# A change to a kernel

A Trainium2 kernel in Tile for eight cores. Each change is traced through the code before it is run; then its result is given, and at the end why.

## The inputs

From the reference program:

~~~python
kernel_name = 'mk_decoder_postln_d1_seqx_r4_565eb8'
~~~

The reference program's inputs, by name, type and shape, before any split over the cores:

~~~text
x: bfloat16 [8, 512, 256]
ctx_1024: bfloat16 [8, 512, 256]
L0_attn_Wq: bfloat16 [256, 256]
L0_attn_bq: bfloat16 [256]
L0_attn_Wk: bfloat16 [256, 64]
L0_attn_bk: bfloat16 [64]
L0_attn_Wv: bfloat16 [256, 64]
L0_attn_bv: bfloat16 [64]
L0_attn_Wo: bfloat16 [256, 256]
L0_attn_bo: bfloat16 [256]
L0_xattn_W_Q: bfloat16 [16, 256, 64]
L0_xattn_W_K: bfloat16 [16, 256, 64]
L0_xattn_W_V: bfloat16 [16, 256, 64]
L0_xattn_W_O: bfloat16 [16, 64, 256]
L0_xattn_b_Q: bfloat16 [16, 64]
L0_xattn_b_K: bfloat16 [16, 64]
L0_xattn_b_V: bfloat16 [16, 64]
L0_xattn_b_O: bfloat16 [256]
L0_ffn_gate_w: bfloat16 [256, 64]
L0_ffn_shared_gate_w: bfloat16 [256, 1]
L0_ffn_shared_gate_up_w: bfloat16 [256, 1024]
L0_ffn_shared_down_w: bfloat16 [512, 256]
L0_ffn_expert_gate_up_w: bfloat16 [64, 256, 256]
L0_ffn_expert_down_w: bfloat16 [64, 128, 256]
~~~

## The kernel

This version passes the check below. Parts that the changes do not touch are left out, as marked.

~~~python
import numpy as np
import concourse.bass as bass
from concourse import mybir
from concourse.libnrt import PhysicalAddress
from concourse.replica_groups import get_dma_mask_from_physical, logical_to_physical_core_id
BF = mybir.dt.bfloat16
F32 = mybir.dt.float32
I32 = mybir.dt.int32
FP = mybir.dt.float16
AF = mybir.ActivationFunctionType
ALU = mybir.AluOpType
AX = mybir.AxisListType.X
GROUPS = [list(range(8))]
MAGIC = 12582912.0
_ALL = ("core_a", "core_b", "hbm")
DUMP = None
def input_shard_spec():
    return {
        "x": (_ALL, None, None),
        "ctx_1024": (_ALL, None, None),
        "L0_ffn_expert_gate_up_w": (_ALL, None, None),
        "L0_ffn_expert_down_w": (_ALL, None, None),
    }
def to_first(logical, rank):
    me = logical_to_physical_core_id(logical, 0)
    there = logical_to_physical_core_id(logical - logical % 8 + rank, 0)
    return there, get_dma_mask_from_physical(me, there)
def _constants():
# ... lines 29 to 37 left out
    dmask = (p[:, None] % 8 == np.arange(8)[None, :]).astype(np.float32)
# ... lines 39 to 41 left out
    pcol = p[:, None].astype(np.float32)
    parts = dict(ident=ident, neg4k=neg4k, negge=negge, ones=ones, dmask=dmask, lomask=lomask,
                 iolo=np.broadcast_to(iolo, (128, 128)), iohi=np.broadcast_to(iohi, (128, 64)))
    parts32 = dict(reset=reset.reshape(128, 256), e128=np.broadcast_to(e128, (128, 256)), own=own, pcol=pcol,
                   ident=ident)
    return parts, parts32
def kernel(tc, ins, outs):
    nc = tc.nc
    import ml_dtypes
    from contextlib import ExitStack
    V, S, G, T, SY = nc.vector, nc.scalar, nc.gpsimd, nc.tensor, nc.sync
    out = outs[0]
    I = lambda n: ins[n]
    with ExitStack() as es:
        cp = es.enter_context(tc.tile_pool(name="const", bufs=1))
        wk = es.enter_context(tc.tile_pool(name="work", bufs=2))
        att = ExitStack()
        apool = att.enter_context(tc.tile_pool(name="attn", bufs=1))
        cur = {"p": apool}
        keep = {"wS", "sgl", "x2r", "x2b", "x2T", "gw", "sgu", "sdn", "egu", "edn", "zeros", "nhalf", "k16", "k32", "io", "eps", "dmf"}
        pp = att.enter_context(tc.tile_pool(name="probs", bufs=6))
        ps = es.enter_context(tc.tile_pool(name="ps_s", bufs=2, space=bass.MemoryType.PSUM))
        pa = es.enter_context(tc.tile_pool(name="ps_a", bufs=2, space=bass.MemoryType.PSUM))
        pm = es.enter_context(tc.tile_pool(name="ps_m", bufs=2, space=bass.MemoryType.PSUM))
        dr = es.enter_context(tc.tile_pool(name="dram", bufs=1, space=bass.MemoryType.DRAM))
        def ct(name, shape, dt=BF):
            return (cp if name in keep else cur["p"]).tile(shape, dt, name=name)
        def load(name, shape, src, dt=BF, eng=None):
            t = ct(name, shape, dt)
            (eng or SY).dma_start(out=t[:], in_=src)
            return t
        def dump(name, ap):
            if DUMP is not None:
                DUMP(nc, name, ap)
# ... lines 76 to 86 left out
        S.dma_start(out=k16[:, 0:128], in_=d16[:, 0:128])
# ... lines 88 to 90 left out
        V.memset(warm[:], 0.0)
        S.activation(out=warm[:], in_=warm[:], func=AF.Exp)
        wq = load("wq", [128, 2, 256], I("L0_attn_Wq")[:, :].rearrange("(a p) n -> p a n", p=128))
        wkk = load("wkk", [128, 2, 64], I("L0_attn_Wk")[:, :].rearrange("(a p) n -> p a n", p=128), eng=S)
        wv = load("wv", [128, 2, 64], I("L0_attn_Wv")[:, :].rearrange("(a p) n -> p a n", p=128), eng=S)
        K16, o = {}, 0
        for k, v in c16.items():
            K16[k] = k16[:, o:o + v.shape[1]]
            o += v.shape[1]
        K32, o = {}, 0
        for k, v in c32.items():
            K32[k] = k32[:, o:o + v.shape[1]]
            o += v.shape[1]
        ident = K16["ident"]
        br = ct("br", [32, 128])
        G.memset(br[:], 0.0)
        G.dma_start(out=br[0:4, :].rearrange("g (h c) -> g h c", c=32)[:, :, 0:16],
                    in_=I("L0_attn_bq")[:].rearrange("(h g d) -> g h d", h=4, g=4))
        G.dma_start(out=br[4:5, :].rearrange("g (h c) -> g h c", c=32)[:, :, 0:16],
                    in_=I("L0_attn_bk")[:].rearrange("(g h d) -> g h d", g=1, h=4))
# ... lines 111 to 119 left out
        KT = ct("KT", [128, 16, 512])
        S.dma_start(out=br2[0:8, :], in_=I("L0_xattn_b_Q")[:, :].rearrange("(a b) e -> a (b e)", b=2))
        S.dma_start(out=br2[8:16, :], in_=I("L0_xattn_b_K")[:, :].rearrange("(a b) e -> a (b e)", b=2))
        c_sb = load("c_sb", [128, 4, 256], I("ctx_1024")[:, :, :].rearrange("o (i p) h -> p (o i) h", p=128))
        bo = load("bo", [128, 256], I("L0_attn_bo")[:].partition_broadcast(128), eng=G)
        WK = ct("WK", [128, 2, 16, 64])
# ... lines 126 to 128 left out
        WV = ct("WV", [128, 2, 16, 64])
# ... lines 130 to 132 left out
        WQ = ct("WQ", [128, 2, 16, 64])
# ... lines 134 to 137 left out
        WO = load("WO", [128, 8, 256], I("L0_xattn_W_O")[:, :, :].rearrange("(a b) e d -> (b e) a d", b=2))
        bO = load("bO", [128, 256], I("L0_xattn_b_O")[:].partition_broadcast(128), eng=G)
        gw = ct("gw", [128, 2, 65])
        SY.dma_start(out=gw[:, :, 0:64], in_=I("L0_ffn_gate_w")[:, :].rearrange("(a p) n -> p a n", p=128))
        with nc.allow_non_contiguous_dma(reason="256 elements"):
            SY.dma_start(out=gw[:, :, 64:65], in_=I("L0_ffn_shared_gate_w")[:, :].rearrange("(a p) n -> p a n", p=128))
        sgu = load("sgu", [128, 2, 1024], I("L0_ffn_shared_gate_up_w")[:, :].rearrange("(a p) n -> p a n", p=128))
        sdn = load("sdn", [128, 4, 256], I("L0_ffn_shared_down_w")[:, :].rearrange("(a p) n -> p a n", p=128))
        SY.dma_start(out=k32[:], in_=d32[:, :])
# ... lines 147 to 149 left out
        ydram = dr.tile([4096, 256], BF, name="ydram")
        xtab = dr.tile([4096, 256], BF, name="xtab")
# ... lines 152 to 159 left out
        def ln_stats(src, name):
            st = wk.tile([128, 6], F32, name=name + "_st")
            V.bn_stats(out=st[:], in_=src)
            mv = wk.tile([128, 2], F32, name=name + "_mv")
            V.bn_aggr(out=mv[:], in_=st[:])
            ve = wk.tile([128, 1], F32, name=name + "_ve")
            V.tensor_scalar(out=ve[:], in0=mv[:, 1:2], scalar1=1e-5, scalar2=None, op0=ALU.add)
            rs = wk.tile([128, 1], F32, name=name + "_rs")
            G.tensor_tensor(out=rs[:], in0=ve[:], in1=nhalf[:, 0:1], op=ALU.pow)
            return mv, rs
        def ln_apply(dst, src, mv, rs):
            V.tensor_scalar(out=dst, in0=src, scalar1=mv[:, 0:1], scalar2=rs[:], op0=ALU.subtract, op1=ALU.mult)
        def layernorm(src, dsts, name):
            mv, rs = ln_stats(src, name)
            for d in dsts:
                ln_apply(d, src, mv, rs)
# ... lines 176 to 185 left out
        VA = ct("VA", [128, 4, 16, 65])
        V.memset(VA[:, :, :, 64:65], 1.0)
        QT = ct("QT", [128, 8, 512])
        Z2 = ct("Z2", [128, 4, 16, 64])
        x2r = ct("x2r", [128, 4, 256], F32)
        x2b = ct("x2b", [128, 4, 256])
        x2T = ct("x2T", [128, 2, 512])
        rl = ct("rl", [128, 2, 4, 16, 1], F32)
        def transpose_in(src, dst, a, pool, act=False):
            t = pool.tile([128, 512], BF, name="m")
            for i in range(4):
                T.transpose(t[:, i * 128:(i + 1) * 128], src[:, i, a * 128:(a + 1) * 128], ident)
            if act:
                S.activation(out=dst[:, a, :], in_=t[:], func=AF.Copy)
            else:
                V.tensor_copy(out=dst[:, a, :], in_=t[:])
        def bias2():
            t = pm.tile([128, 32], BF, name="m")
            T.transpose(t[:], br2[:], ident[0:32, 0:32])
            V.tensor_copy(out=bcol2[:], in_=t[:])
        def q1proj(g, hf, pool, act=False):
            t = pool.tile([128, 256], F32, name="m")
            for a in range(2):
                T.matmul(t[:], wqp[:, a, g, :, :], xT[:, a, hf * 256:(hf + 1) * 256], start=a == 0, stop=a == 1)
            o = qT[:, g, hf * 256:(hf + 1) * 256]
            if act:
                S.activation(out=o, in_=t[:], func=AF.Identity, bias=bcols[:, g:g + 1])
            else:
                V.tensor_scalar(out=o, in0=t[:], scalar1=bcols[:, g:g + 1], scalar2=None, op0=ALU.add)
        def v1proj():
            t = pm.tile([128, 4, 64], F32, name="m")
            for kb in range(4):
                for a in range(2):
                    T.matmul(t[:, kb, :], xT[:, a, kb * 128:(kb + 1) * 128], wv[:, a, :], start=a == 0, stop=a == 1)
            V.tensor_tensor(out=va[:, :, :, 0:16], in0=t[:].rearrange("p k (h d) -> p k h d", h=4),
                            in1=bv[:].rearrange("p (o h d) -> p o h d", o=1, h=4).to_broadcast([128, 4, 4, 16]), op=ALU.add)
        open_ = {}
        def kproj(hp, a, pool):
            if a == 0:
                open_["k", hp] = pool.tile([128, 512], F32, name="m")
            t = open_["k", hp]
            T.matmul(t[:], WK[:, a, 2 * hp:2 * hp + 2, :], cT[:, a, :], start=a == 0, stop=a == 1)
            if a == 1:
                kt = wk.tile([128, 512], BF, name="kt")
                V.tensor_scalar(out=kt[:], in0=t[:], scalar1=bcol2[:, 8 + hp:9 + hp], scalar2=None, op0=ALU.add)
                for h2 in range(2):
                    r = slice(64 * h2, 64 * h2 + 64)
                    G.tensor_copy(out=KT[r, 2 * hp + h2, :], in_=kt[r, :])
        def vproj(kb, hf, a, pool):
            if a == 0:
                open_["v", kb, hf] = pool.tile([128, 512], F32, name="m")
            t = open_["v", kb, hf]
            T.matmul(t[:], cT[:, a, kb * 128:(kb + 1) * 128], WV[:, a, 8 * hf:8 * hf + 8, :], start=a == 0, stop=a == 1)
            if a == 1:
                V.tensor_tensor(out=VA[:, kb, 8 * hf:8 * hf + 8, 0:64], in0=t[:].rearrange("p (h e) -> p h e", e=64),
                                in1=bV[:, hf * 512:(hf + 1) * 512].rearrange("p (h e) -> p h e", e=64), op=ALU.add)
        def qproj(q0, n, part, half, pool):
            m = 512 // n
            if half == 0:
                open_["q", q0, part] = pool.tile([128, m, n], F32, name="m")
            t = open_["q", q0, part]
            for j in range(half * m // 2, (half + 1) * m // 2):
                hp = part * m + j
                for a in range(2):
                    T.matmul(t[:, j, :], WQ[:, a, 2 * hp:2 * hp + 2, :], x1T[:, a, q0:q0 + n], start=a == 0, stop=a == 1)
            if half == 1:
                V.tensor_tensor(out=QT[:, part * m:part * m + m, q0:q0 + n], in0=t[:],
                                in1=bcol2[:, part * m:part * m + m].rearrange("p (j o) -> p j o", o=1).to_broadcast([128, m, n]), op=ALU.add)
        acc1 = {}
        class Step1:
            lag = 0
            def __init__(self, tiles, g, h0):
                self.tiles, self.g, self.h0 = tiles, g, h0
                self.nq, self.nh = 128 * len(tiles), 2 // len(tiles)
            def scores(self):
                q0 = self.tiles[0] * 128
                st = ps.tile([128, self.nh, 4, self.nq], F32, name="s")
                for h in range(self.nh):
                    for kb in range(4):
                        T.matmul(st[:, h, kb, :], kTp[:, self.h0 + h, kb * 128:(kb + 1) * 128], qT[:, self.g, q0:q0 + self.nq], start=True, stop=True)
                self.p = pp.tile([128, self.nh, 4, self.nq], BF, name="p")
                S.activation(out=self.p[:], in_=st[:], func=AF.Exp, scale=0.25, bias=shift[:])
            def values(self):
                if self.g == 0 and self.h0 == 0:
                    for i in self.tiles:
                        acc1[i] = pa.tile([128, 272], F32, name="acc")
                for h in range(self.nh):
                    c = (self.g * 4 + self.h0 + h) * 17
                    for n_, i in enumerate(self.tiles):
                        for kb in range(4):
                            T.matmul(acc1[i][:, c:c + 17], self.p[:, h, kb, n_ * 128:(n_ + 1) * 128], va[:, kb, self.h0 + h, :],
                                     start=kb == 0, stop=kb == 3)
        class Step2:
            lag = 1
            def __init__(self, tiles, hp):
                self.tiles, self.hp = tiles, hp
                self.base = tiles[0] * 128
                self.pieces, o = [], 0
                for kb in range(tiles[-1] + 1):
                    q0 = max(0, kb * 128 - self.base)
                    self.pieces.append((kb, q0, 128 * len(tiles) - q0, o))
                    o += 128 * len(tiles) - q0
                self.o = o
            def scores(self):
                st = ps.tile([128, 2, 512], F32, name="s")
                self.p = p = pp.tile([128, 2, 512], BF, name="p")
                for h2 in range(2):
                    for kb, q0, n, c in self.pieces:
                        T.matmul(st[:, h2, c:c + n], KT[:, 2 * self.hp + h2, kb * 128:(kb + 1) * 128],
                                 QT[:, self.hp, self.base + q0:self.base + q0 + n], start=True, stop=True)
                S.activation(out=p[:, :, 0:self.o], in_=st[:, :, 0:self.o], func=AF.Exp, scale=0.125, bias=shift[:])
                for kb, q0, n, c in self.pieces:
                    d = kb * 128 - self.base
# ... lines 299 to 302 left out
            def values(self):
                nt = len(self.tiles)
                per = 2 // nt
                if self.hp % per == 0:
                    acc1["c"] = pa.tile([128, nt, 2 * per, 65], F32, name="acc")
                acc = acc1["c"]
                for h2 in range(2):
                    hl = (self.hp % per) * 2 + h2
                    for n_, i in enumerate(self.tiles):
                        for kb, q0, n, c in self.pieces[:i + 1]:
                            b = c + n_ * 128 - q0
                            T.matmul(acc[:, n_, hl, :], self.p[:, h2, b:b + 128], VA[:, kb, 2 * self.hp + h2, :], start=kb == 0, stop=kb == i)
                if self.hp % per == per - 1:
                    h0 = 2 * (self.hp - per + 1)
                    t0 = self.tiles[0]
                    r = rl[:, 1, t0:t0 + nt, h0:h0 + 2 * per, :]
                    V.reciprocal(out=r, in_=acc[:, :, :, 64:65])
                    V.tensor_tensor(out=Z2[:, t0:t0 + nt, h0:h0 + 2 * per, :], in0=acc[:, :, :, 0:64],
                                    in1=r.to_broadcast([128, nt, 2 * per, 64]), op=ALU.mult)
        tmp = {}
        def sl(i):
            return slice(i * 128, (i + 1) * 128) if isinstance(i, int) else bass.ds(i * 128, 128)
        def kk(i):
            return i if isinstance(i, int) else "loop"
        def row(t, i):
            return t[:, i, :] if isinstance(i, int) else t[:, bass.ds(i, 1), :].rearrange("p o h -> p (o h)")
        def post1a(i):
            a3 = acc1[i][:].rearrange("p (h c) -> p h c", c=17)
            V.reciprocal(out=rl[:, 0, i], in_=a3[:, :, 16:17])
            z = wk.tile([128, 16, 16], BF, name="z1")
            V.tensor_tensor(out=z[:], in0=a3[:, :, 0:16], in1=rl[:, 0, i].to_broadcast([128, 16, 16]), op=ALU.mult)
            post1t(z, i)
        def post1t(z, i):
            zf = z[:].rearrange("p h d -> p (h d)")
            t = pm.tile([128, 2, 128], BF, name="m")
            for a in range(2):
                T.transpose(t[:, a, :], zf[:, a * 128:(a + 1) * 128], ident)
            tmp["zT", kk(i)] = wk.tile([128, 2, 128], BF, name="zT1")
            V.tensor_copy(out=tmp["zT", kk(i)][:], in_=t[:])
        def post1b(i):
            o_ = pm.tile([128, 256], F32, name="m")
            for a in range(2):
                T.matmul(o_[:], tmp["zT", kk(i)][:, a, :], wo[:, a, :], start=a == 0, stop=a == 1)
            pre = wk.tile([128, 256], F32, name="pre")
            V.tensor_tensor(out=pre[:], in0=o_[:], in1=row(xb, i), op=ALU.add)
            tmp["x", kk(i)] = wk.tile([128, 256], BF, name="x1b")
            layernorm(pre[:], [tmp["x", kk(i)][:], row(x1r, i)], "ln1")
            G.tensor_tensor(out=row(x1r, i), in0=row(x1r, i), in1=bO[:], op=ALU.add)
        def post1c(i):
            t = pm.tile([128, 2, 128], BF, name="m")
            for a in range(2):
                T.transpose(t[:, a, :], tmp["x", kk(i)][:, a * 128:(a + 1) * 128], ident)
            V.tensor_copy(out=x1T[:, :, sl(i)], in_=t[:])
        def post2a(i):
            post2t(Z2[:, i, :, :].rearrange("p h e -> p (h e)"), i)
        def post2t(zf, i):
            t = pm.tile([128, 8, 128], BF, name="m")
            for a in range(8):
                T.transpose(t[:, a, :], zf[:, a * 128:(a + 1) * 128], ident)
            tmp["zT", kk(i)] = wk.tile([128, 8, 128], BF, name="zT2")
            V.tensor_copy(out=tmp["zT", kk(i)][:], in_=t[:])
        def post2b(i):
            o_ = pm.tile([128, 256], F32, name="m")
            for a in range(8):
                T.matmul(o_[:], tmp["zT", kk(i)][:, a, :], WO[:, a, :], start=a == 0, stop=a == 7)
            pre = wk.tile([128, 256], F32, name="pre")
            V.tensor_tensor(out=pre[:], in0=o_[:], in1=row(x1r, i), op=ALU.add)
            tmp["pre", kk(i)] = pre[:], *ln_stats(pre[:], "ln1")
        def post2n(i):
            ln_apply(row(x2b, i), *tmp["pre", kk(i)])
        def post2r(i):
            ln_apply(row(x2r, i), *tmp["pre", kk(i)])
        z3T = ct("z3T", [128, 8, 128])
        def post2c(i, act=False):
            t = pm.tile([128, 2, 128], BF, name="m")
            for a in range(2):
                T.transpose(t[:, a, :], row(x2b, i)[:, a * 128:(a + 1) * 128], ident)
            if act:
                S.activation(out=x2T[:, :, sl(i)], in_=t[:], func=AF.Copy)
            else:
                V.tensor_copy(out=x2T[:, :, sl(i)], in_=t[:])
        wS = ct("wS", [128, 8, 4, 8])
        sgl = ct("sgl", [128, 4, 1], F32)
        def gate_l(i):
            lg = tmp["lg", kk(i)] = pm.tile([128, 65], F32, name="m")
            for a in range(2):
                T.matmul(lg[:], x2T[:, a, sl(i)], gw[:, a, :], start=a == 0, stop=a == 1)
        def gate_x(i):
            lg = tmp["lg", kk(i)]
            m8 = wk.tile([128, 8], F32, name="m8")
            V.max(out=m8[:], in_=lg[:, 0:64])
            nm = wk.tile([128, 1], F32, name="nm")
            V.tensor_scalar(out=nm[:], in0=m8[:, 0:1], scalar1=-1.0, scalar2=None, op0=ALU.mult)
            ex = wk.tile([128, 64], F32, name="ex")
            S.activation(out=ex[:], in_=lg[:, 0:64], func=AF.Exp, bias=nm[:])
            mk = wk.tile([128, 64], F32, name="mk")
            V.tensor_scalar(out=mk[:], in0=lg[:, 0:64], scalar1=m8[:, 7:8], scalar2=1.0, op0=ALU.is_ge, op1=ALU.subtract)
            S.activation(out=row(sgl, i), in_=lg[:, 64:65], func=AF.Copy)
            tmp["g", kk(i)] = ex, mk
        def gate_n(i):
            ex, mk = tmp["g", kk(i)]
            sm = wk.tile([128, 1], F32, name="sm")
            V.scalar_tensor_tensor(out=ex[:], in0=mk[:], scalar=1.0, in1=ex[:], op0=ALU.add, op1=ALU.mult, accum_out=sm[:])
            V.reciprocal(out=sm[:], in_=sm[:])
            w = wS[:, :, i, :] if isinstance(i, int) else wS[:, :, bass.ds(i, 1), :].rearrange("p s o e -> p (s o) e")
            V.scalar_tensor_tensor(out=w, in0=ex[:].rearrange("p (s e) -> p s e", s=8), scalar=sm[:],
                                   in1=mk[:].rearrange("p (s e) -> p s e", s=8), op0=ALU.mult, op1=ALU.add)
        def gate_a(i):
            gate_l(i)
            gate_x(i)
            gate_n(i)
        flag = ct("flag", [1, 1], I32)
        ok = ct("ok", [128, 128])
        def in_range(c0, c1):
            r = rl[:].rearrange("p a i h o -> p (a i h o)")[:, c0:c1]
            V.tensor_scalar(out=ok[:, c0:c1], in0=r, scalar1=1e-30, scalar2=None, op0=ALU.is_ge)
            V.scalar_tensor_tensor(out=ok[:, c0:c1], in0=r, scalar=1e25, in1=ok[:, c0:c1], op0=ALU.is_le, op1=ALU.mult)
        def count():
            cnt = wk.tile([128, 1], BF, name="cnt")
            with nc.allow_low_precision("whole numbers up to 128"):
                V.tensor_reduce(out=cnt[:], in_=ok[:], axis=AX, op=ALU.add)
            return cnt
        def check(cnt):
            t = pm.tile([1, 1], F32, name="m")
            T.matmul(t[:], cnt[:], K16["ones"][:, 0:1], start=True, stop=True)
            V.tensor_scalar(out=flag[:], in0=t[:], scalar1=16383.5, scalar2=None, op0=ALU.is_lt)
        def head_max(src, scale):
            mx = apool.tile([128, 1], F32, name="mx")
            V.tensor_reduce(out=mx[:], in_=src, axis=AX, op=ALU.max)
            V.tensor_scalar(out=mx[:], in0=mx[:], scalar1=-scale, scalar2=None, op0=ALU.mult)
            p = apool.tile([128, 512], BF, name="pf")
            S.activation(out=p[:], in_=src, func=AF.Exp, scale=scale, bias=mx[:])
            t = pm.tile([128, 4, 128], BF, name="m")
            for kb in range(4):
                T.transpose(t[:, kb, :], p[:, kb * 128:(kb + 1) * 128], ident)
            pT = apool.tile([128, 4, 128], BF, name="pT")
            V.tensor_copy(out=pT[:], in_=t[:])
            return pT
        def with_row_max(o3):
            zz = apool.tile([128, 16, 16], BF, name="zz")
            with tc.For_i(0, 4) as i:
                with tc.For_i(0, 16) as hd:
                    acc = pm.tile([128, 17], F32, name="m")
                    st = pa.tile([128, 512], F32, name="acc")
                    T.matmul(st[:], qT[:].rearrange("p g q -> p (g q)")[:, bass.ds((hd & 12) * 128 + i * 128, 128)], row(kTp, hd & 3), start=True, stop=True)
                    pT = head_max(st[:], 0.25)
                    for kb in range(4):
                        T.matmul(acc[:], pT[:, kb, :], row(va[:, kb], hd & 3), start=kb == 0, stop=kb == 3)
                    r = apool.tile([128, 1], F32, name="rf")
                    V.reciprocal(out=r[:], in_=acc[:, 16:17])
                    V.tensor_scalar(out=row(zz, hd), in0=acc[:, 0:16], scalar1=r[:], scalar2=None, op0=ALU.mult)
                post1t(zz, i)
                post1b(i)
                post1c(i)
            with tc.For_i(0, 8) as hp:
                t = pm.tile([128, 512], F32, name="m")
# ... lines 459 to 461 left out
            ki = apool.tile([128, 512], I32, name="ki")
            G.iota(ki[:], pattern=[[1, 512]], base=0, channel_multiplier=0)
            kf = apool.tile([128, 512], F32, name="kf")
            V.tensor_copy(out=kf[:], in_=ki[:])
            qi = apool.tile([128, 4], I32, name="qi")
            G.iota(qi[:], pattern=[[128, 4]], base=0, channel_multiplier=1)
            qf = apool.tile([128, 4], F32, name="qf")
            V.tensor_copy(out=qf[:], in_=qi[:])
            z2 = apool.tile([128, 16, 64], BF, name="z2")
            with tc.For_i(0, 4) as i:
                hide = apool.tile([128, 512], F32, name="hide")
                V.tensor_scalar(out=hide[:], in0=kf[:], scalar1=qf[:, bass.ds(i, 1)], scalar2=-3e38, op0=ALU.is_gt, op1=ALU.mult)
                with tc.For_i(0, 16) as hd:
                    acc = pm.tile([128, 65], F32, name="m")
                    st = pa.tile([128, 512], F32, name="acc")
                    T.matmul(st[:], QT[:].rearrange("p a q -> p (a q)")[:, bass.ds((hd & 14) * 256 + i * 128, 128)], row(KT, hd), start=True, stop=True)
                    sm_ = apool.tile([128, 512], F32, name="scf")
                    V.tensor_tensor(out=sm_[:], in0=st[:], in1=hide[:], op=ALU.add)
                    pT = head_max(sm_[:], 0.125)
                    for kb in range(4):
                        T.matmul(acc[:], pT[:, kb, :], row(VA[:, kb], hd), start=kb == 0, stop=kb == 3)
                    r = apool.tile([128, 1], F32, name="rf2")
                    V.reciprocal(out=r[:], in_=acc[:, 64:65])
                    V.tensor_scalar(out=row(z2, hd), in0=acc[:, 0:64], scalar1=r[:], scalar2=None, op0=ALU.mult)
                post2t(z2[:].rearrange("p h e -> p (h e)"), i)
                for a in range(8):
                    T.matmul(o3, tmp["zT", kk(i)][:, a, :], WO[:, a, :], start=a == 0, stop=a == 7)
                pre = wk.tile([128, 256], F32, name="pre")
                V.tensor_tensor(out=pre[:], in0=o3, in1=row(x1r, i), op=ALU.add)
                layernorm(pre[:], [row(x2b, i), row(x2r, i)], "ln1")
                post2c(i)
                gate_a(i)
        fill = {}
        def at(n, f, *a):
            fill.setdefault(n, []).append((f, a))
        at(0, q1proj, 1, 0, pm)
        at(1, q1proj, 2, 0, pm)
        at(2, q1proj, 3, 0, pm)
        at(2, transpose_in, c_sb, cT, 0, pm)
        at(3, transpose_in, c_sb, cT, 1, pm)
        at(3, bias2)
        for g in range(4):
            at(5 + 2 * g, q1proj, g, 1, pm)
        def halves(n, f, *a):
            at(n, f, *a, 0, pm)
            at(n + 1, f, *a, 1, pm)
        for i in range(6):
            halves(4 + 2 * i, kproj, i)
        halves(16, vproj, 0, 0)
        halves(18, vproj, 1, 0)
        for i in range(6, 8):
            halves(20 + 2 * i - 12, kproj, i)
        for i in range(4):
            halves(24 + 2 * i, qproj, 0, 256, i)
        halves(32, qproj, 256, 128, 0)
        halves(34, vproj, 0, 1)
        at(36, vproj, 1, 1, 0, pm)
        at(36, vproj, 1, 1, 1, pm)
        halves(37, qproj, 256, 128, 1)
        halves(39, vproj, 2, 0)
# ... lines 522 to 526 left out
        for i, (a_, b_, c_) in enumerate(((16, 18, 21), (17, 19, 22), (24, 26, 29), (32, 34, 37))):
            at(a_, post1a, i)
            at(b_, post1b, i)
            at(c_, post1c, i)
        for i, (a_, b_, c_) in enumerate(((43, 44, 47), (45, 46, 49), (50, 51, 55))):
            at(a_, post2a, i)
            at(b_, post2b, i)
            at(b_ if i < 2 else 54, post2n, i)
            if i < 2:
                at(b_, post2r, i)
            at(c_, post2c, i)
            if i == 2:
                at(52, in_range, 0, 112)
            if i < 2:
                at(c_ + 2, gate_a, i)
        steps = [Step1([0, 1], g, h) for g in range(4) for h in range(4)]
        steps += [Step1([i], g, h) for i in (2, 3) for g in range(4) for h in (0, 2)]
        steps += [Step2(tl, hp) for tl in ([0, 1], [2], [3]) for hp in range(8)]
        region = ExitStack()
        region.enter_context(tc.manual_schedule(engines={mybir.EngineType.PE}))
        if True:
            for a in range(2):
                V.tensor_copy(out=wqp[:, a, :, :, 0:16], in_=wq[:, a, :].rearrange("p (h g d) -> p g h d", h=4, g=4))
            V.tensor_copy(out=wkp[:, :, :, 0:16], in_=wkk[:].rearrange("p a (h d) -> p a h d", h=4))
            t = pa.tile([128, 32], BF, name="acc")
            transpose_in(x_sb, xT, 0, pm)
            transpose_in(x_sb, xT, 1, pm, True)
            T.transpose(t[:], br[:], ident[0:32, 0:32])
            V.tensor_copy(out=bcols[:], in_=t[:])
            tk = pa.tile([128, 512], F32, name="acc")
            for a in range(2):
                T.matmul(tk[:], wkp[:, a, :, :], xT[:, a, :], start=a == 0, stop=a == 1)
            def kpad(h):
                r = slice(32 * h, 32 * h + 32)
                V.tensor_scalar(out=kTp[r, h, :], in0=tk[r, :], scalar1=bcols[r, 4:5], scalar2=None, op0=ALU.add)
            kpad(0)
            q1proj(0, 0, pm, True)
            for h in range(1, 4):
                kpad(h)
            steps[0].scores()
            v1proj()
            steps[1].scores()
            for i in range(4):
                G.tensor_tensor(out=xb[:, i, :], in0=x_sb[:, i, :], in1=bo[:], op=ALU.add)
            io = ct("io", [128, 1024], mybir.dt.int16)
            G.iota(io[:], pattern=[[1, 1024]], base=128, channel_multiplier=0, allow_small_or_imprecise_dtypes=True)
            dmf = ct("dmf", [128, 8], FP)
            G.tensor_copy(out=dmf[:], in_=K16["dmask"])
            late = []
            tail = ExitStack()
            for n, s_ in enumerate(steps):
                if n + 2 < len(steps):
                    steps[n + 2].scores()
                if s_.lag:
                    late.append(s_)
                    if len(late) > 2:
                        late.pop(0).values()
                else:
                    s_.values()
                for f, a in fill.get(n, ()):
                    f(*a)
            tail.enter_context(tc.manual_schedule(engines={mybir.EngineType.DVE, mybir.EngineType.Activation, mybir.EngineType.Pool}))
            late[0].values()
            late[1].values()
            z3 = Z2[:, 3, :, :].rearrange("p h e -> p (h e)")
            def heads(a0, a1, pool, name):
                t = pool.tile([128, 8, 128], BF, name=name)
                for a in range(a0, a1):
                    T.transpose(t[:, a, :], z3[:, a * 128:(a + 1) * 128], ident)
                return t
            t = heads(0, 6, pm, "m")
            S.activation(out=z3T[:, 0:6, :], in_=t[:, 0:6, :], func=AF.Copy)
            in_range(112, 128)
            t = heads(6, 8, pa, "acc")
            o3 = ps.tile([128, 256], F32, name="s")[:]
            for a in range(6):
                T.matmul(o3, z3T[:, a, :], WO[:, a, :], start=a == 0, stop=False)
            V.tensor_copy(out=z3T[:, 6:8, :], in_=t[:, 6:8, :])
            cnt = count()
            check(cnt)
            for a in range(6, 8):
                T.matmul(o3, z3T[:, a, :], WO[:, a, :], start=False, stop=a == 7)
            post2r(2)
            bad = nc.values_load(flag[:], min_val=0, max_val=1, skip_runtime_bounds_check_because="the comparison writes 0 or 1")
            with tc.If(bad != 0, preferred_fallthrough_block=False):
                with_row_max(o3)
            pre = wk.tile([128, 256], F32, name="pre")
# ... lines 614 to 616 left out
            gate_x(2)
            ln_apply(x2b[:, 3, :], pre[:], mv, rs)
            post2c(3, True)
            gate_n(2)
            gate_l(3)
            ln_apply(x2r[:, 3, :], pre[:], mv, rs)
            gate_x(3)
            gate_n(3)
        dump("x2", x2r[:])
        att.close()
        cur["p"] = es.enter_context(tc.tile_pool(name="moe", bufs=1, reuse_waits="tile"))
        wb = ct("wb", [128, 32, 8])
        with tc.collective(replica_groups=GROUPS, shared_outs=[wb[:], xtab[:]], sems=2) as cc:
            n1 = cc.remote_dma_broadcast_einops(wb[:].rearrange("p (r i) e -> p r (i e)", r=8), wS[:].rearrange("p s i e -> p s (i e)"),
                                                 remote_sem=cc.sems[0], rearrange="R p S f -> S p R f")
            n2 = cc.remote_dma_broadcast_einops(xtab[:].rearrange("(r p i) h -> r p (i h)", r=8, p=128),
                                                x2b[:].rearrange("p i h -> p (i h)"), remote_sem=cc.sems[1], repeat="R p f -> S R p f")
            cc.wait_inc(cc.sems[0], n1, acquire=[wb[:]])
            cc.wait_inc(cc.sems[1], n2, acquire=[xtab[:]])
        act_s = ct("act_s", [128, 4, 512])
        def shared_up(f):
            st = ps.tile([128, 2, 512], F32, name="s")
            for u in range(2):
                for a in range(2):
                    T.matmul(st[:, u, :], sgu[:, a, u * 512 + f * 128:u * 512 + (f + 1) * 128], x2T[:, a, :], start=a == 0, stop=a == 1)
            sg = wk.tile([128, 512], F32, name="sg")
            S.activation(out=sg[:], in_=st[:, 0, :], func=AF.Tanh, scale=0.5)
            return f, st, sg
        def shared_gate(f, st, sg):
            shared_gate1(f, st, sg)
            shared_gate2(f, st, sg)
        def shared_gate1(f, st, sg):
            V.scalar_tensor_tensor(out=sg[:], in0=sg[:], scalar=1.0, in1=st[:, 0, :], op0=ALU.add, op1=ALU.mult)
        def shared_gate2(f, st, sg):
            V.tensor_tensor(out=act_s[:, f, :], in0=st[:, 1, :], in1=sg[:], op=ALU.mult)
        base = ct("base", [128, 4, 256], F32)
        sgs = ct("sgs", [128, 4, 1], F32)
        def shared_out():
            S.activation(out=sgs[:], in_=sgl[:], func=AF.Tanh, scale=0.5)
            V.tensor_scalar(out=sgs[:], in0=sgs[:], scalar1=1.0, scalar2=0.25, op0=ALU.add, op1=ALU.mult)
            for i in range(4):
                t = pm.tile([128, 256], F32, name="m")
                for f in range(4):
                    T.matmul(t[:], act_s[:, f, i * 128:(i + 1) * 128], sdn[:, f, :], start=f == 0, stop=f == 3)
                V.scalar_tensor_tensor(out=base[:, i, :], in0=t[:], scalar=sgs[:, i, :], in1=x2r[:, i, :], op0=ALU.mult, op1=ALU.add)
        late = [shared_up(0), shared_up(1)]
        shared_gate1(*late[0])
        mask = ct("mask", [128, 8, 32])
        V.tensor_scalar(out=mask[:], in0=wb[:].rearrange("p q e -> p e q"), scalar1=0.0, scalar2=None, op0=ALU.is_ge)
        shared_gate2(*late.pop(0))
        mflat = mask[:].rearrange("p e q -> p (e q)")
        cu = pm.tile([128, 2, 256], F32, name="m")
        T.matmul(cu[:, 0, :], K16["ones"], mflat, start=True, stop=True)
        T.matmul(cu[:, 1, :], K16["negge"], mflat, start=True, stop=False)
        T.matmul(cu[:, 1, :], K16["neg4k"], mflat, start=False, stop=True)
        late.append(shared_up(2))
        sc = ct("sc", [128, 256], F32)
        V.tensor_tensor_scan(out=sc[:], data0=K32["reset"], data1=cu[:, 0, :], initial=0.0, op0=ALU.mult, op1=ALU.add)
        pos = ct("pos", [128, 8, 32], F32)
        pf = pos[:].rearrange("p e q -> p (e q)")
        V.scalar_tensor_tensor(out=pf, in0=cu[:, 1, :], scalar=4088.5, in1=sc[:], op0=ALU.add, op1=ALU.add)
        key = ct("key", [128, 8, 32], F32)
        kf = key[:].rearrange("p e q -> p (e q)")
        G.tensor_tensor(out=kf, in0=K32["e128"], in1=pf, op=ALU.subtract)
        hb = ct("hb", [128, 32, 8], FP)
        V.tensor_scalar(out=hb[:], in0=pos[:].rearrange("p e q -> p q e"), scalar1=16 * MAGIC, scalar2=16 * MAGIC, op0=ALU.add, op1=ALU.subtract)
        lob = ct("lob", [128, 32, 8], FP)
        V.scalar_tensor_tensor(out=lob[:], in0=pos[:].rearrange("p e q -> p q e"), scalar=7.5, in1=hb[:], op0=ALU.add, op1=ALU.subtract)
        L = ct("L", [128, 32], F32)
        ohl = ct("ohl", [128, 32, 16, 8], FP)
        oh = ct("oh", [128, 32, 8, 8], FP)
        rhs = ct("rhs", [128, 3, 32, 64], FP)
        ix = pm.tile([128, 3, 8, 8], F32, name="m")
        NQ = 8
        hv = ct("hv", [128, 32, 8], FP)
        def hot_hi(qs):
            V.tensor_tensor(out=oh[:, qs], in0=hb[:, qs].rearrange("p q (o e) -> p q o e", o=1).to_broadcast([128, NQ, 8, 8]),
                            in1=K16["iohi"].rearrange("p (o l e) -> p o l e", o=1, l=8).to_broadcast([128, NQ, 8, 8]), op=ALU.is_equal)
            S.activation(out=rhs[:, 0, qs].rearrange("p q f -> p (q f)"), in_=oh[:, qs].rearrange("p q l e -> p (q l e)"),
                         func=AF.Copy, scale=K32["pcol"])
        hot_hi(slice(0, NQ))
        V.scalar_tensor_tensor(out=kf, in0=pf, scalar=120.5, in1=kf, op0=ALU.is_lt, op1=ALU.mult)
        V.tensor_reduce(out=L[:], in_=key[:].rearrange("p e q -> p q e"), axis=AX, op=ALU.max)
        V.tensor_scalar(out=hv[:], in0=L[:].rearrange("p (q o) -> p q o", o=1).to_broadcast([128, 32, 8]),
                        scalar1=-1.0, scalar2=2176.0, op0=ALU.mult, op1=ALU.add)
        for q0 in range(0, 32, NQ):
# ... lines 703 to 707 left out
            V.tensor_tensor(out=rhs[:, 1, qs].rearrange("p q (l e) -> p q l e", l=8), in0=oh[:, qs],
                            in1=wb[:, qs].rearrange("p q (o e) -> p q o e", o=1).to_broadcast([128, NQ, 8, 8]), op=ALU.mult)
            V.tensor_tensor(out=ohl[:, qs], in0=lob[:, qs].rearrange("p q (o e) -> p q o e", o=1).to_broadcast([128, NQ, 16, 8]),
                            in1=K16["iolo"].rearrange("p (o l e) -> p o l e", o=1, l=16).to_broadcast([128, NQ, 16, 8]), op=ALU.is_equal)
            for q in range(q0, q0 + NQ):
                T.matmul(ix[:].rearrange("p v l e -> p v (l e)"), ohl[:, q], rhs[:, :, q, :], start=q == 0, stop=q == 31)
        below = ct("below", [128, 8, 32])
        V.tensor_scalar(out=below[:].rearrange("p e q -> p (e q)"), in0=sc[:], scalar1=K32["pcol"], scalar2=None, op0=ALU.is_le)
        rr = ct("rr", [128, 8, 1], F32)
        V.tensor_reduce(out=rr[:], in_=below[:], axis=AX, op=ALU.add)
        rt = ct("rt", [128, 8], F32)
        tf = rr[:].rearrange("p e o -> p (e o)")
        V.tensor_scalar(out=tf, in0=tf, scalar1=31.0, scalar2=None, op0=ALU.min)
        V.tensor_scalar(out=rt[:], in0=tf, scalar1=-1.5, scalar2=0.25, op0=ALU.add, op1=ALU.mult)
        V.tensor_scalar(out=rt[:], in0=rt[:], scalar1=MAGIC, scalar2=MAGIC, op0=ALU.add, op1=ALU.subtract)
        V.scalar_tensor_tensor(out=rt[:], in0=rt[:], scalar=508.0, in1=tf, op0=ALU.mult, op1=ALU.add)
        dm = ct("dm", [128, 24, 8], F32)
        red = ct("red", [128, 24, 1], F32)
        lh2 = ct("lh2", [128, 24, 16], FP)
        ixf = ix[:].rearrange("p v l e -> p (v l) e")
        def collect(v0, v1, pool, name):
            r, n = slice(8 * v0, 8 * v1), 8 * (v1 - v0)
            V.tensor_tensor(out=dm[:, r], in0=ixf[:, r], in1=K16["dmask"].rearrange("p (o e) -> p o e", o=1).to_broadcast([128, n, 8]), op=ALU.mult)
            V.tensor_reduce(out=red[:, r], in_=dm[:, r], axis=AX, op=ALU.add)
            V.tensor_tensor(out=lh2[:, r], in0=red[:, r].to_broadcast([128, n, 16]),
                            in1=K16["lomask"].rearrange("p (o l) -> p o l", o=1).to_broadcast([128, n, 16]), op=ALU.mult)
            t = pool.tile([128, 3, 8], F32, name=name)
            for v in range(v0, v1):
                T.matmul(t[:, v, :], lh2[:, v * 8:(v + 1) * 8, :], dmf[:], start=True, stop=True)
            return t
        mt = collect(0, 1, pa, "acc")
        rowi = ct("rowi", [128, 8], I32)
        V.scalar_tensor_tensor(out=rowi[:], in0=mt[:, 0, :], scalar=4.0, in1=rt[:], op0=ALU.mult, op1=ALU.add)
        rr2 = ct("rr2", [128, 8], F32)
        V.scalar_tensor_tensor(out=rr2[:], in0=mt[:, 0, :], scalar=4.0, in1=rt[:], op0=ALU.mult, op1=ALU.add)
        mt = collect(1, 3, pm, "m")
        shared_gate(*late.pop(0))
        late.append(shared_up(3))
        wh = ct("wh", [128, 8], F32)
        V.tensor_scalar(out=wh[:], in0=mt[:, 1, :], scalar1=0.5, scalar2=None, op0=ALU.mult)
        hc = ct("hc", [128, 8], F32)
        V.tensor_copy(out=hc[:], in_=mt[:, 2, :])
        ish = ct("ish", [128, 8], F32)
        V.tensor_tensor(out=ish[:], in0=hc[:], in1=K32["own"], op=ALU.is_equal)
        cmb = ct("cmb", [128, 8, 1024])
        xs = ct("xs", [128, 8, 256])
        xsT = ct("xsT", [128, 8, 2, 128])
        oe = ct("oe", [128, 8, 256])
        for e in range(7, -1, -1):
            G.indirect_dma_start(out=xs[:, e, :], out_offset=None, in_=xtab[:],
                                 in_offset=bass.IndirectOffsetOnAxis(ap=rowi[:, e:e + 1], axis=0))
        def combine(e1):
            for e in (e1, e1 - 1):
                V.tensor_scalar(out=cmb[:, e, 0:128 * (e + 1)], in0=io[:, 0:128 * (e + 1)], scalar1=hc[:, e:e + 1], scalar2=wh[:, e:e + 1],
                                op0=ALU.is_equal, op1=ALU.mult)
        combine(7)
        V.scalar_tensor_tensor(out=ish[:], in0=ish[:], scalar=-65536.0, in1=rr2[:], op0=ALU.mult, op1=ALU.add)
        scat = ct("scat", [128, 8], I32)
        V.tensor_scalar(out=scat[:], in0=ish[:], scalar1=65536.0, scalar2=None, op0=ALU.add)
        for g_ in late:
            shared_gate(*g_)
        yh = ct("yh", [128, 8, 256])
        scs = []
        gates = {}
        def spread(e1):
            t = pm.tile([128, 2, 2, 128], BF, name="m")
            for k in range(2):
                for a in range(2):
                    T.transpose(t[:, k, a, :], xs[:, e1 - k, a * 128:(a + 1) * 128], ident)
            S.activation(out=xsT[:, 7 - e1:9 - e1], in_=t[:], func=AF.Copy)
        def up(e1):
            gps = pa.tile([128, 2, 2, 128], F32, name="acc")
            for u in range(2):
                for k in range(2):
                    for a in range(2):
                        T.matmul(gps[:, u, k, :], egu[:, e1 - k, a, u * 128:(u + 1) * 128], xsT[:, 7 - e1 + k, a, :], start=a == 0, stop=a == 1)
            sg = wk.tile([128, 256], F32, name="sge")
            gf = gps[:, 0].rearrange("p e c -> p (e c)")
            S.activation(out=sg[:], in_=gf, func=AF.Tanh, scale=0.5)
            V.scalar_tensor_tensor(out=sg[:], in0=sg[:], scalar=1.0, in1=gf, op0=ALU.add, op1=ALU.mult)
            gates[e1] = wk.tile([128, 2, 128], BF, name="ac")
            V.tensor_tensor(out=gates[e1][:].rearrange("p e c -> p (e c)"), in0=gps[:, 1].rearrange("p e c -> p (e c)"), in1=sg[:], op=ALU.mult)
        def down(e1):
            t = pm.tile([128, 2, 256], F32, name="m")
            for k in range(2):
                T.matmul(t[:, k, :], gates[e1][:, k, :], edn[:, e1 - k, :], start=True, stop=True)
            S.activation(out=oe[:, 7 - e1:9 - e1, :], in_=t[:], func=AF.Copy)
        part_ = {}
        def merge(e1, src):
            if src == 7:
                part_[e1] = [ps.tile([128, 2, 512], F32, name="s")]
# ... lines 799 to 802 left out
                        T.matmul(t[:, k, 0:256], cmb[:, e, (e1 - k) * 128:(e1 - k + 1) * 128], oe[:, 7 - e, :], start=e == 7, stop=e == e1 - k)
            if src == e1:
                for k in range(2):
                    h = e1 - k
                    V.tensor_copy(out=yh[:, 7 - h, :], in_=t[:, k, 0:256])
                    sc_ = G.indirect_dma_start(out=ydram[:], out_offset=bass.IndirectOffsetOnAxis(ap=scat[:, h:h + 1], axis=0),
                                               in_=yh[:, 7 - h, :], in_offset=None, bounds_check=4095, oob_is_err=False)
                    for q in scs:
                        tc.declare_no_dep(sc_.ins, q.ins, reason="rows are disjoint")
                    scs.append(sc_)
        spread(7)
        up(7)
        combine(5)
        spread(5)
        up(5)
        combine(3)
        spread(3)
        down(7)
        up(3)
        combine(1)
        merge(7, 7)
        down(5)
        spread(1)
        merge(5, 7)
        merge(5, 5)
# ... lines 828 to 837 left out
        shared_out()
        tail.close()
        t = ps.tile([128, 512], F32, name="s")
        for r in range(18):
            T.matmul(t[:], ident, yh[:, 6:8, :].rearrange("p e h -> p (e h)"), start=True, stop=True)
        ya = ct("ya", [128, 8, 4, 256])
        fin = ct("fin", [128, 4, 256])
        fall = ct("fall", [128, 8, 4, 256])
        yin = ydram[:].rearrange("(s p i) h -> (s p) (i h)", s=8, p=128)
        last = ExitStack()
        last.enter_context(tc.manual_schedule(engines={mybir.EngineType.DVE, mybir.EngineType.Activation, mybir.EngineType.Pool}))
        with tc.collective(replica_groups=GROUPS, shared_outs=[ya[:], fall[:]], sems=8) as cc:
            ns = []
            for i in range(4):
                ns.append(cc.remote_dma_broadcast_einops(ya[:, :, i], yin[:, i * 256:(i + 1) * 256], remote_sem=cc.sems[i], rearrange="R (S p) f -> S p R f"))
                for q in scs:
                    tc.add_manual_dep(cc.last_trigger.ins, q.ins.name,
                                      mybir.DependencyInfo(mybir.DependencyClass.Sync, mybir.DependencyReason.DATA), reason="scattered rows")
            norm = []
            def send(i):
                b, mv, rs = norm[i]
                V.reciprocal(out=rs[:], in_=rs[:])
                ln_apply(fin[:, i], b, mv, rs)
            for i in range(4):
                cc.wait_inc(cc.sems[i], ns[i], acquire=[ya[:, :, i]])
                t = pa.tile([128, 256], F32, name="acc")
                for r in range(8):
# ... lines 865 to 869 left out
                st = wk.tile([128, 6], F32, name="l3s")
                V.bn_stats(out=st[:], in_=b)
                mv = wk.tile([128, 2], F32, name="l3m")
                V.bn_aggr(out=mv[:], in_=st[:])
                rs = wk.tile([128, 1], F32, name="l3r")
                S.activation(out=rs[:], in_=mv[:, 1:2], func=AF.Sqrt, bias=eps[:])
                norm.append((b, mv, rs))
            send(3)
            for arm in tc.SwitchCoreId([mybir.EngineType.Pool, mybir.EngineType.SP], n=128):
                rank = arm.logical % 8
                if rank:
                    phys, mask = to_first(arm.logical, 0)
                    pa_ = PhysicalAddress.from_phys(phys)
                    for i in range(4):
                        cc.remote_dma(fall[:, rank, i], fin[:, i], remote_sem=cc.sems[4 + i], pid=pa_.pnc, routing_id=pa_.rid, dma_engine_mask=mask)
                else:
                    due = sum(bin(to_first(arm.logical + r, 0)[1]).count("1") for r in range(1, 8))
                    for i in range(4):
                        SY.dma_start(out=out[0, i * 128:(i + 1) * 128, :], in_=fin[:, i])
                        cc.wait_inc(cc.sems[4 + i], due, acquire=[fall[:, 1:8, i]])
                        for r0, r1 in ((1, 4), (4, 8)):
                            SY.dma_start(out=out[r0:r1, i * 128:(i + 1) * 128, :].rearrange("r p h -> p r h"), in_=fall[:, r0:r1, i])
        last.close()
        region.close()
~~~

## The check

Each version is built for the chip and then run in the instruction-level simulator with its race detector on. The run must end, and the outputs must be finite and agree with the reference within bounds. A version can fail by a data race, a semaphore race, a deadlock, NaN or inf, wrong values, a read of memory that it has not written, or a refusal by the build. The simulator fills memory that was never written with NaN and refuses most reads of bytes that still belong to an earlier tile. Tile gives a tile its slot at its first write; tiles of one tag take their slots in the order in which the code first writes them, while other ready work may be reordered; a deadlock over slots is found when the kernel is built.

## Change 1, to the kernel above

~~~diff
--- before.py
+++ after.py
@@ -492,6 +492,9 @@
                 post2c(i)
                 gate_a(i)
         fill = {}
+        dmf = ct("dmf", [128, 8], FP)
+        def half_mask():
+            V.tensor_copy(out=dmf[:], in_=K16["dmask"])
         def at(n, f, *a):
             fill.setdefault(n, []).append((f, a))
         at(0, q1proj, 1, 0, pm)
@@ -500,6 +503,7 @@
         at(2, transpose_in, c_sb, cT, 0, pm)
         at(3, transpose_in, c_sb, cT, 1, pm)
         at(3, bias2)
+        at(40, half_mask)
         for g in range(4):
             at(5 + 2 * g, q1proj, g, 1, pm)
         def halves(n, f, *a):
@@ -570,8 +574,6 @@
                 G.tensor_tensor(out=xb[:, i, :], in0=x_sb[:, i, :], in1=bo[:], op=ALU.add)
             io = ct("io", [128, 1024], mybir.dt.int16)
             G.iota(io[:], pattern=[[1, 1024]], base=128, channel_multiplier=0, allow_small_or_imprecise_dtypes=True)
-            dmf = ct("dmf", [128, 8], FP)
-            G.tensor_copy(out=dmf[:], in_=K16["dmask"])
             late = []
             tail = ExitStack()
             for n, s_ in enumerate(steps):
@@ -626,29 +628,34 @@
         att.close()
         cur["p"] = es.enter_context(tc.tile_pool(name="moe", bufs=1, reuse_waits="tile"))
         wb = ct("wb", [128, 32, 8])
-        with tc.collective(replica_groups=GROUPS, shared_outs=[wb[:], xtab[:]], sems=2) as cc:
+        swap = ExitStack()
+        cc = swap.enter_context(tc.collective(replica_groups=GROUPS, shared_outs=[wb[:], xtab[:]], sems=2))
+        if True:
             n1 = cc.remote_dma_broadcast_einops(wb[:].rearrange("p (r i) e -> p r (i e)", r=8), wS[:].rearrange("p s i e -> p s (i e)"),
                                                  remote_sem=cc.sems[0], rearrange="R p S f -> S p R f")
             n2 = cc.remote_dma_broadcast_einops(xtab[:].rearrange("(r p i) h -> r p (i h)", r=8, p=128),
                                                 x2b[:].rearrange("p i h -> p (i h)"), remote_sem=cc.sems[1], repeat="R p f -> S R p f")
             cc.wait_inc(cc.sems[0], n1, acquire=[wb[:]])
-            cc.wait_inc(cc.sems[1], n2, acquire=[xtab[:]])
         act_s = ct("act_s", [128, 4, 512])
-        def shared_up(f):
-            st = ps.tile([128, 2, 512], F32, name="s")
+        def shared_up(f, pair=False):
+            if pair:
+                st = [pa.tile([128, 512], F32, name="acc")[:] for _ in range(2)]
+            else:
+                t = ps.tile([128, 2, 512], F32, name="s")
+                st = [t[:, 0, :], t[:, 1, :]]
             for u in range(2):
                 for a in range(2):
-                    T.matmul(st[:, u, :], sgu[:, a, u * 512 + f * 128:u * 512 + (f + 1) * 128], x2T[:, a, :], start=a == 0, stop=a == 1)
+                    T.matmul(st[u], sgu[:, a, u * 512 + f * 128:u * 512 + (f + 1) * 128], x2T[:, a, :], start=a == 0, stop=a == 1)
             sg = wk.tile([128, 512], F32, name="sg")
-            S.activation(out=sg[:], in_=st[:, 0, :], func=AF.Tanh, scale=0.5)
+            S.activation(out=sg[:], in_=st[0], func=AF.Tanh, scale=0.5)
             return f, st, sg
         def shared_gate(f, st, sg):
             shared_gate1(f, st, sg)
             shared_gate2(f, st, sg)
         def shared_gate1(f, st, sg):
-            V.scalar_tensor_tensor(out=sg[:], in0=sg[:], scalar=1.0, in1=st[:, 0, :], op0=ALU.add, op1=ALU.mult)
+            V.scalar_tensor_tensor(out=sg[:], in0=sg[:], scalar=1.0, in1=st[0], op0=ALU.add, op1=ALU.mult)
         def shared_gate2(f, st, sg):
-            V.tensor_tensor(out=act_s[:, f, :], in0=st[:, 1, :], in1=sg[:], op=ALU.mult)
+            V.tensor_tensor(out=act_s[:, f, :], in0=st[1], in1=sg[:], op=ALU.mult)
         base = ct("base", [128, 4, 256], F32)
         sgs = ct("sgs", [128, 4, 1], F32)
         def shared_out():
@@ -669,7 +676,7 @@
         T.matmul(cu[:, 0, :], K16["ones"], mflat, start=True, stop=True)
         T.matmul(cu[:, 1, :], K16["negge"], mflat, start=True, stop=False)
         T.matmul(cu[:, 1, :], K16["neg4k"], mflat, start=False, stop=True)
-        late.append(shared_up(2))
+        late += [shared_up(2), shared_up(3, True)]
         sc = ct("sc", [128, 256], F32)
         V.tensor_tensor_scan(out=sc[:], data0=K32["reset"], data1=cu[:, 0, :], initial=0.0, op0=ALU.mult, op1=ALU.add)
         pos = ct("pos", [128, 8, 32], F32)
@@ -735,14 +742,13 @@
             for v in range(v0, v1):
                 T.matmul(t[:, v, :], lh2[:, v * 8:(v + 1) * 8, :], dmf[:], start=True, stop=True)
             return t
-        mt = collect(0, 1, pa, "acc")
+        mt = collect(0, 1, pm, "m")
         rowi = ct("rowi", [128, 8], I32)
         V.scalar_tensor_tensor(out=rowi[:], in0=mt[:, 0, :], scalar=4.0, in1=rt[:], op0=ALU.mult, op1=ALU.add)
         rr2 = ct("rr2", [128, 8], F32)
         V.scalar_tensor_tensor(out=rr2[:], in0=mt[:, 0, :], scalar=4.0, in1=rt[:], op0=ALU.mult, op1=ALU.add)
         mt = collect(1, 3, pm, "m")
-        shared_gate(*late.pop(0))
-        late.append(shared_up(3))
+        shared_gate(*late.pop())
         wh = ct("wh", [128, 8], F32)
         V.tensor_scalar(out=wh[:], in0=mt[:, 1, :], scalar1=0.5, scalar2=None, op0=ALU.mult)
         hc = ct("hc", [128, 8], F32)
@@ -753,6 +759,8 @@
         xs = ct("xs", [128, 8, 256])
         xsT = ct("xsT", [128, 8, 2, 128])
         oe = ct("oe", [128, 8, 256])
+        cc.wait_inc(cc.sems[1], n2, acquire=[xtab[:]])
+        swap.close()
         for e in range(7, -1, -1):
             G.indirect_dma_start(out=xs[:, e, :], out_offset=None, in_=xtab[:],
                                  in_offset=bass.IndirectOffsetOnAxis(ap=rowi[:, e:e + 1], axis=0))
@@ -764,8 +772,7 @@
         V.scalar_tensor_tensor(out=ish[:], in0=ish[:], scalar=-65536.0, in1=rr2[:], op0=ALU.mult, op1=ALU.add)
         scat = ct("scat", [128, 8], I32)
         V.tensor_scalar(out=scat[:], in0=ish[:], scalar1=65536.0, scalar2=None, op0=ALU.add)
-        for g_ in late:
-            shared_gate(*g_)
+        shared_gate(*late.pop(0))
         yh = ct("yh", [128, 8, 256])
         scs = []
         gates = {}
@@ -812,6 +819,7 @@
                     scs.append(sc_)
         spread(7)
         up(7)
+        shared_gate(*late.pop(0))
         combine(5)
         spread(5)
         up(5)
~~~

### Trace

1. Hunks in order.
 - `dmf` moves up to just after `fill = {}`, with `half_mask` as its writer, on `V` instead of `G`.
 - `at(40, half_mask)` queues that writer at step 40.
 - The old `dmf` tile and its Pool copy go.
 - The swap collective becomes an `ExitStack`; the wait on `cc.sems[1]` leaves this spot.
 - `shared_up(f, pair)` can take two `pa` tiles "acc" instead of one `ps` tile "s"; readers use `st[0]`, `st[1]`.
 - `shared_up(3, True)` is now issued beside `shared_up(2)`.
 - `collect(0, 1)` goes from `pa`/"acc" to `pm`/"m".
 - `late.pop(0)` plus a later `shared_up(3)` becomes `late.pop()`.
 - The `cc.sems[1]` wait and `swap.close()` stand before the gathers.
 - The loop over `late` becomes one gate there and one after `up(7)`.

2. `dmf`. Is it written before its first read, under that name? `ct("dmf", ...)` finds "dmf" in `keep`, so it lives in `cp` and survives `att.close()`. The list `steps` holds 16 + 16 + 24 = 56 entries, so n runs 0..55 and `fill.get(40)` is reached. `V.tensor_copy(out=dmf[:], in_=K16["dmask"])` is an SBUF-to-SBUF bf16-to-fp16 copy, legal on the Vector engine. The reader `T.matmul(..., dmf[:], ...)` in `collect` comes much later. Closed.

3. The delayed wait. Does anything read `xtab` between the old and the new wait? The printed reads of `xtab[:]` after the exchange are the `G.indirect_dma_start(out=xs[:, e, :], ... in_=xtab[:])` calls, directly after `cc.wait_inc(cc.sems[1], n2, acquire=[xtab[:]])`. The `wb` wait stays before `mask`. `n2` and `cc` keep their names until `swap.close()`; the second collective rebinds `cc` only afterwards. How the builder treats ordinary work inside an open collective is not printed; nothing here shows a fault.

4. PSUM banks. `ps` has two slots of 4 KiB (`[128, 2, 512]` F32), thus 4 banks; `pa` 2 and `pm` 2: 8 banks, unchanged. Each `pa.tile([128, 512], F32)` is 2048 bytes, one bank, and each matmul output `st[u]` stays in one bank. The two tiles are both written by `shared_up(3, True)` and are live until `shared_gate` of f = 3. Earlier "acc" tiles, the last being `t = heads(6, 8, pa, "acc")`, have had their reader `V.tensor_copy(out=z3T[:, 6:8, :], ...)`. The next "acc" tile is `gps` in `up(7)`, written after the f = 3 gate. No cycle in `pa`.

5. `pm` for `collect(0, 1)`. In order of first write: `cu`, `ix`, then the first `mt`, then the second `mt`. `cu` is last read by the `sc` scan and the `pf` line, so its slot is free for the first `mt`. The second `mt` is written after `lh2[:, r]` for v = 1, 2, which follows the last read of `ix`; the first `mt` has been read by `rowi` and `rr2` before that. A slot is therefore available. Closed.

6. `ps`. `shared_up(0)` and `shared_up(1)` take slots 0 and 1. `shared_gate1(*late[0])` and `shared_gate2(*late.pop(0))` finish f = 0, and `shared_up(2)` takes slot 0. f = 1 and f = 2 stay held. The next "s" tile in print is `part_[7]` in `merge(7, 7)`, after both remaining gates: f = 1 is gated before `yh`, f = 2 after `up(7)`. Those slots come free in time.

7. The list, by hand.
 - Start: `late = [0, 1]`.
 - After the f = 0 gate: `[1]`.
 - After `late += [shared_up(2), shared_up(3, True)]`: `[1, 2, 3]`.
 - `shared_gate(*late.pop())` takes f = 3: `[1, 2]`.
 - `shared_gate(*late.pop(0))` takes f = 1, and the one after `up(7)` takes f = 2.
 All four columns of `act_s` get a writer before `shared_out`. But the order of gates is 0, 3, 1, 2, while the order of the `shared_up` calls is 0, 1, 2, 3.

8. The other tile of `shared_up`: `sg = wk.tile([128, 512], F32, name="sg")`, in `wk`, opened with `bufs=2`. The `pair` argument moves the PSUM tiles only. Is there a slot for a third live `sg`?
 - f = 0: Tanh writes slot A.
 - f = 1: Tanh writes slot B.
 - f = 0 gated on the Vector engine by `shared_gate1`, `shared_gate2`: A is released.
 - f = 2: Tanh writes A.
 - f = 3: Tanh needs a slot. B is held by f = 1, whose readers are the two instructions of `shared_gate` for f = 1; A is held by f = 2, whose readers come still later.
 So the f = 3 line `S.activation(out=sg[:], in_=st[0], func=AF.Tanh, scale=0.5)` waits for the gate of f = 1.

9. Can the Vector engine run the f = 1 gate first? `tail.enter_context(tc.manual_schedule(engines={DVE, Activation, Pool}))` (engine names shortened) was entered before the last attention values, and `tail.close()` comes only after `shared_out()`. In that region these engines keep the written order. The Vector stream has `shared_gate` of f = 3 right after `mt = collect(1, 3, pm, "m")`, and `shared_gate` of f = 1 after `scat`. The f = 3 gate reads `sg` of f = 3, so it waits for the f = 3 Tanh. Cycle:
 - f = 3 Tanh waits for release of `sg` f = 1;
 - that release waits for the f = 1 gate on the Vector engine;
 - the f = 1 gate stands behind the f = 3 gate in Vector order;
 - the f = 3 gate waits for the f = 3 Tanh.

10. Does the block come even sooner? The Activation stream is in written order too, so `hot_hi`'s `S.activation(out=rhs[:, 0, qs]...)` stands behind the f = 3 Tanh. The `ix` matmuls need `rhs`, so the first `collect` on the Vector engine has no data either. This tightens the same cycle. The preceding order escaped it: f = 1 was gated first and `shared_up(3)` was written after, so `sg` f = 3 took the freed slot. Nothing in print gives "sg" a third slot; `sge` in `up` is another name, and sharing one tag would only add demand.

11. Weighing. `dmf`, the delayed `xtab` wait, `pm`, `pa` and `ps` all close. The `sg` tag has two slots and three live tiles, with the release placed behind its own waiter under a fixed engine order. That is certain on every schedule and is a slot deadlock, which is found when the kernel is built, before any value is computed. Forecast: deadlock.

Verdict before the run: it deadlocks (chance of passing: 4 in 100).

### Result

The version deadlocked.

~~~text
concourse.bass_interp.DeadlockException: Deadlock detected!
Tile sg_2062 (needed by I-2063, InstActivation from kernel.py::650) is waiting for a slot of tag 'sg' (without tag= or offset=, a tile's tag is its name) of pool 'work' (bufs=2); all of that tag's slots are held by sg_2039, sg_2054.
If the tiles on a line above must be live at the same time, raise bufs= for their tag or give some of them another tag.
Core 0, ins I-2081, InstActivation from kernel.py::702 deadlocked waiting for instruction I-2063, InstActivation from kernel.py::650 to start in instruction I-2081
Core 0, ins I-2088, InstMatmult from kernel.py::720 deadlocked waiting for instruction I-2081, InstActivation from kernel.py::702 to complete in instruction I-2088
Core 0, ins I-2089, InstMatmult from kernel.py::720 deadlocked waiting for instruction I-2081, InstActivation from kernel.py::702 to complete in instruction I-2089
Core 0, ins I-2089, InstMatmult from kernel.py::720 deadlocked waiting for instruction I-2088, InstMatmult from kernel.py::720 to start in instruction I-2089
Core 0, ins I-2090, InstMatmult from kernel.py::720 deadlocked waiting for instruction I-2089, InstMatmult from kernel.py::720 to start in instruction I-2090
Core 0, ins I-2092, InstMatmult from kernel.py::720 deadlocked waiting for instruction I-209
~~~

## Trying a fix

Steps 8 to 10 found this fault. Tile `sg_2062` belongs to the f = 3 Tanh (I-2063, line 650); the holders `sg_2039` and `sg_2054` are f = 1 and f = 2. I-2081 at line 702 and the matmuls at line 720 wait behind it. The third live `sg` needs storage of its own.

~~~diff
--- before.py
+++ after.py
@@ -647,5 +647,5 @@
                 for a in range(2):
                     T.matmul(st[u], sgu[:, a, u * 512 + f * 128:u * 512 + (f + 1) * 128], x2T[:, a, :], start=a == 0, stop=a == 1)
-            sg = wk.tile([128, 512], F32, name="sg")
+            sg = wk.tile([128, 512], F32, name="sgp" if pair else "sg")
             S.activation(out=sg[:], in_=st[0], func=AF.Tanh, scale=0.5)
             return f, st, sg
~~~

Only `shared_up(3, True)` takes the new tag, so its Tanh no longer waits for the f = 1 gate, and `hot_hi` follows it. Tag `sg` then holds f = 1 and f = 2 in two slots. The new tag adds 2 slots of 2048 bytes, 4 KiB per partition; the printed tiles leave more room than that. The main remaining risk is the ordinary work inside the longer-open collective, which the deadlock kept from running. Chance of passing: 84 in 100.

The patched version passed the check.

The run confirms that a separate tag for the f = 3 Tanh output removes the slot deadlock; the patched version was not run on a chip. The patch cures the fault and adds no order. It keeps the early `shared_up(3, True)` and gives up SBUF space alone: two slots of 2 KiB per partition. Gating f = 1 before `late += [shared_up(2), shared_up(3, True)]`, with the later pops adjusted, is another place, which was not run. No run tested the other hunks alone.

## Why change 1 failed

Tiles of one tag share that tag's slots, and a slot is released by the last access to its tile, here its last reader; the message itself states which tag ran out. Under `manual_schedule` each engine named there keeps its own written order, so the Vector engine cannot run the gate of f = 1, which releases the slot, ahead of earlier Vector work that itself waits for the f = 3 Tanh. Before the change, f = 1 was gated by `shared_gate(*late.pop(0))` and only then did `late.append(shared_up(3))` write its `sg`, so two slots were enough.

On a chip. The build stops while the instructions are being ordered, so no program exists and nothing reaches a chip.

The trace in hindsight. The forecast was right. Step 8 decided it, by counting the `sg` tiles apart from the PSUM tiles that `pair` moves; steps 9 and 10 closed the cycle, and step 10's Activation path is the one the message prints. One clause of step 4 is false: `t = heads(6, 8, pa, "acc")` is not the last earlier "acc" tile, since `with_row_max`, called after it inside `tc.If`, allocates `st = pa.tile([128, 512], F32, name="acc")` in both of its `hd` loops. Those tiles have their readers inside the block, so the conclusion that `pa` closes stands. The patched version keeps every other hunk of the change and passed, so under the check the hunks work together: the `dmf` move, the wait on `cc.sems[1]` left in an open collective, and the `pa`, `pm` and `ps` slots. Step 6 rested on a partly left-out `merge`.

To carry over. When a change issues a producer earlier, count the live tiles of every tag that its function allocates, not just the tag it moves, and where they outnumber the slots, check that the release that frees a slot does not stand, in a fixed engine order or through the data it needs, behind work that waits for the write that needs that slot.
